# Longer skipped prefix in the first recurrence pass, with the pass's lag and the saved-state copy moved to match

A Trainium2 kernel in raw Bass, reviewed for correctness before it was run.

## The reference

~~~python
import numpy as np
import jax
import jax.numpy as jnp
def _softmax(x, axis=-1):
    return jax.nn.softmax(x, axis=axis)
def _gelu(x):
    return jax.nn.gelu(x, approximate=True)
def _silu(x):
    return jax.nn.silu(x)
def _sigmoid(x):
    return jax.nn.sigmoid(x)
def _layernorm(x, axis=-1, eps=1e-05):
    m = jnp.mean(x, axis=axis, keepdims=True)
    v = jnp.var(x, axis=axis, keepdims=True)
    return (x - m) / jnp.sqrt(v + eps)
def _scatter_add(tgt, idx, src, axis=0):
    return tgt.at[idx].add(src)
def _segment_sum(src, seg, n):
    return jax.ops.segment_sum(src, seg, n)
kernel_name = 'mk_adaln_d1_jaxref_r4_bd4b18'
def setup_inputs(seed: int=0):
    np.random.seed(seed)
    _w = jnp.asarray
    def _L0_attn_setup():
        import jax, jax.numpy as jnp
        import numpy as np
        LN_EPS = 1e-05
        key = jax.random.key(seed)
        ks = jax.random.split(key, 4)
        B_, S, D = (32, 256, 256)
        return {'x': jax.random.normal(ks[0], (B_, S, D), dtype=jnp.float32), 'A': jax.random.normal(ks[1], (D, D), dtype=jnp.float32) * 0.01, 'B': jax.random.normal(ks[2], (D, D), dtype=jnp.float32) * 0.01, 'C': jax.random.normal(ks[3], (D, D), dtype=jnp.float32) * 0.01, 'gamma': jnp.ones((D,), dtype=jnp.float32), 'beta': jnp.zeros((D,), dtype=jnp.float32)}
    _L0_attn_in = _L0_attn_setup()
    def _L0_ffn_setup():
        import jax, jax.numpy as jnp
        import numpy as np
        from jax import lax
        T, B, I, M, O = (64, 64, 256, 256, 256)
        def _xavier(key, shape):
            fan_out, fan_in = shape
            limit = float(np.sqrt(6.0 / (fan_in + fan_out)))
            return jax.random.uniform(key, shape, jnp.float32, -limit, limit)
        key = jax.random.key(seed)
        ks = jax.random.split(key, 9)
        x = jax.random.normal(ks[0], (T, B, I), jnp.float32)
        return {'x': x, 'wf': _xavier(ks[1], (M, I)), 'uf': _xavier(ks[2], (M, M)), 'bf': jnp.zeros((M,), jnp.float32), 'wi': _xavier(ks[3], (M, I)), 'ui': _xavier(ks[4], (M, M)), 'bi': jnp.zeros((M,), jnp.float32), 'wc': _xavier(ks[5], (M, I)), 'uc': _xavier(ks[6], (M, M)), 'bc': jnp.zeros((M,), jnp.float32), 'wo': _xavier(ks[7], (O, I)), 'uo': _xavier(ks[8], (O, M)), 'bo': jnp.zeros((O,), jnp.float32), 'in_c': jnp.zeros((M,), jnp.float32)}
    _L0_ffn_in = _L0_ffn_setup()
    _L0_c = _w((lambda *s: np.random.randn(*s).astype(np.float32) * 0.05)(8, 256))
    _L0_wmod = _w((lambda *s: np.random.randn(*s).astype(np.float32) * 0.05)(256, 6 * 256) * 256 ** (-0.5))
    _d = {'L0_attn_x': _L0_attn_in['x'], 'L0_attn_A': _L0_attn_in['A'], 'L0_attn_B': _L0_attn_in['B'], 'L0_attn_C': _L0_attn_in['C'], 'L0_attn_gamma': _L0_attn_in['gamma'], 'L0_attn_beta': _L0_attn_in['beta'], 'L0_ffn_wf': _L0_ffn_in['wf'], 'L0_ffn_uf': _L0_ffn_in['uf'], 'L0_ffn_bf': _L0_ffn_in['bf'], 'L0_ffn_wi': _L0_ffn_in['wi'], 'L0_ffn_ui': _L0_ffn_in['ui'], 'L0_ffn_bi': _L0_ffn_in['bi'], 'L0_ffn_wc': _L0_ffn_in['wc'], 'L0_ffn_uc': _L0_ffn_in['uc'], 'L0_ffn_bc': _L0_ffn_in['bc'], 'L0_ffn_wo': _L0_ffn_in['wo'], 'L0_ffn_uo': _L0_ffn_in['uo'], 'L0_ffn_bo': _L0_ffn_in['bo'], 'L0_ffn_in_c': _L0_ffn_in['in_c'], 'L0_c': _L0_c, 'L0_wmod': _L0_wmod}
    _x0 = _d['L0_attn_x']
    _d['L0_attn_x'] = jax.random.normal(jax.random.fold_in(jax.random.key(seed), 1), (8, 1024, 256), dtype=_x0.dtype)
    del _x0
    return _d
def reference(L0_attn_x, L0_attn_A, L0_attn_B, L0_attn_C, L0_attn_gamma, L0_attn_beta, L0_ffn_wf, L0_ffn_uf, L0_ffn_bf, L0_ffn_wi, L0_ffn_ui, L0_ffn_bi, L0_ffn_wc, L0_ffn_uc, L0_ffn_bc, L0_ffn_wo, L0_ffn_uo, L0_ffn_bo, L0_ffn_in_c, L0_c, L0_wmod):
    def _L0_attn_ref(x, A, B, C, gamma, beta):
        import jax, jax.numpy as jnp
        import numpy as np
        LN_EPS = 1e-05
        batch, seq_len, d = x.shape
        xb = jnp.einsum('bsd,ed->sbe', x, B)
        def step(h, xb_t):
            h = jnp.tanh(h @ A.T + xb_t)
            y = h @ C.T
            return (h, y)
        h0 = jnp.zeros((batch, d), dtype=x.dtype)
        _, ys = jax.lax.scan(step, h0, xb)
        out = jnp.transpose(ys, (1, 0, 2)) + x
        mu = jnp.mean(out, axis=-1, keepdims=True)
        var = jnp.mean(jnp.square(out - mu), axis=-1, keepdims=True)
        return (out - mu) * jax.lax.rsqrt(var + LN_EPS) * gamma + beta
    def _L0_ffn_ref(x, wf, uf, bf, wi, ui, bi, wc, uc, bc, wo, uo, bo, in_c):
        import jax, jax.numpy as jnp
        import numpy as np
        from jax import lax
        T, B, I, M, O = (64, 64, 256, 256, 256)
        def _xavier(key, shape):
            fan_out, fan_in = shape
            limit = float(np.sqrt(6.0 / (fan_in + fan_out)))
            return jax.random.uniform(key, shape, jnp.float32, -limit, limit)
        batch = x.shape[1]
        c0 = jnp.broadcast_to(in_c, (batch, in_c.shape[0]))
        def step(c, xt):
            ft = jax.nn.sigmoid(xt @ wf.T + c @ uf.T + bf)
            it = jax.nn.sigmoid(xt @ wi.T + c @ ui.T + bi)
            gt = jnp.tanh(xt @ wc.T + c @ uc.T + bc)
            c = ft * c + it * gt
            return (c, None)
        c_final, _ = lax.scan(step, c0, x)
        h = jnp.tanh(jnp.einsum('tbi,oi->tbo', x, wo) + c_final @ uo.T + bo)
        return h
    x = L0_attn_x
    mod = (_silu(L0_c) @ L0_wmod).reshape(L0_c.shape[0], 6, 1, -1)
    sa, ca, ga, sb, cb, gb = (mod[:, 0], mod[:, 1], mod[:, 2], mod[:, 3], mod[:, 4], mod[:, 5])
    ga = (2 * (ga >= 0) - 1) * jnp.maximum(jnp.abs(ga), 0.25)
    gb = (2 * (gb >= 0) - 1) * jnp.maximum(jnp.abs(gb), 0.25)
    h = _layernorm(x, axis=-1) * (1 + ca) + sa
    x = x + ga * _L0_attn_ref(h, L0_attn_A, L0_attn_B, L0_attn_C, L0_attn_gamma, L0_attn_beta)
    h = _layernorm(x, axis=-1) * (1 + cb) + sb
    x = x + gb * _L0_ffn_ref(h, L0_ffn_wf, L0_ffn_uf, L0_ffn_bf, L0_ffn_wi, L0_ffn_ui, L0_ffn_bi, L0_ffn_wc, L0_ffn_uc, L0_ffn_bc, L0_ffn_wo, L0_ffn_uo, L0_ffn_bo, L0_ffn_in_c)
    return x
_drawn_inputs = setup_inputs
def setup_inputs(seed=0):
    import zlib
    import numpy as np
    out = dict(_drawn_inputs(seed))
    spreads = {'L0_attn_gamma': (1.0, 0.2),
     'L0_attn_beta': (0.0, 0.36),
     'L0_ffn_bf': (0.0, 0.8),
     'L0_ffn_bi': (0.0, 0.8),
     'L0_ffn_bc': (0.0, 0.657),
     'L0_ffn_bo': (0.0, 0.489),
     'L0_ffn_in_c': (0.0, 0.8)}
    factors = {'L0_attn_A': 8.0,
     'L0_attn_B': 8.0,
     'L0_attn_C': 8.0,
     'L0_ffn_wf': 2.867,
     'L0_ffn_uf': 5.144,
     'L0_ffn_ui': 4.082}
    for name, (base, spread) in spreads.items():
        noise = np.random.default_rng([zlib.crc32(name.encode()), seed]).standard_normal(out[name].shape)
        drawn = base * np.exp(spread * noise) if base else spread * noise
        out[name] = jnp.asarray(drawn.astype(out[name].dtype))
    for name, factor in factors.items():
        out[name] = (out[name] * factor).astype(out[name].dtype)
    return out
~~~

## The kernel before

This version passed the check below.

Parts that the change does not touch are left out, as marked.

~~~python
import concourse.bass as bass
from concourse import mybir
from contextlib import ExitStack
class At:
    def __init__(self, i, c):
        self.i, self.c = i, c
    def lin(self, k, c0=0):
        c = k * self.c + c0
        return c if isinstance(self.i, int) else self.i * (2 * k) + c
    def half(self, k, back, c0=0):
        c = k * ((self.c - back) // 2) + c0
        return c if isinstance(self.i, int) else self.i * k + c
def adaln_kernel(nc, x, A, B, C, gamma, beta, wf, uf, bf, wi, ui, bi, wc, uc, bc, wo, uo, bo, in_c, cond, wmod, out):
    f32 = mybir.dt.float32
    f32r = mybir.dt.float32r
    i32 = mybir.dt.int32
    ALU = mybir.AluOpType
    ACT = mybir.ActivationFunctionType
    AX = mybir.AxisListType
    P = 128
    NB, S, D = x.shape
    K = P // NB
    L = S // K
    H = D // P
    SKIP = 16
    PAIRS = L // 2
    SP0 = SKIP // 2
    RP1 = PAIRS - SP0
    W = 2 * D
    EPS = 1e-5
    TOL = 2.0 ** -18
    R1LAG = 5
    UNITS1 = PAIRS + 4
    EARLY = ["B", "A", "C"]
    LATE = ["wf", "wi", "wc", "uf", "ui", "uc", "wo", "uo"]
    FIRST = ["cond", "ca", "x0", "sa", "B", "x1", "x2", "wm1", "A", "x3", "wm2", "x4", "C", "x5"]
    LOADS = {3: ["bias"], 4: ["x6"], 5: ["x7", "wf"], 6: ["wi"], 7: ["wc"], 8: ["uf"], 9: ["ui"], 10: ["uc"],
             11: ["wo"], 12: ["uo"], 26: ["tabs"]}
    PEELED = 18
    RAW = 12
    THREE = 8
    TB = 16
    NT = L // TB
    HT = TB // 2
    POS = TB * K
    ML = 8
    XL = 10
    OL = XL + 9
    NU = NT * NB
    U0 = UNITS1 - RP1 - R1LAG
    LATE1 = {32: (0, 1), 33: (2, 3), 34: (4, 5), 35: (6, 7)}
    CSEQ = [(0, 0, 0, 7), (0, 0, 2, 7), (0, 1, 0, 8), (0, 0, 4, 8), (0, 0, 6, 8), (0, 1, 2, 9), (0, 1, 4, 10), (0, 1, 6, 11)]
    CSEQ += [(T, j, 2 * q, 8 * T + 4 + 4 * j + q) for T in range(1, NT) for j in range(2) for q in range(4)]
    UNITS2 = NU + XL + 1
    NWX = 11
    LAST = NU - NB
    ON_POOL = (LAST, LAST + 2)
    HELD = NU - 4
    ON_DVE = (LAST + 1, LAST + 3, HELD, HELD + 1, HELD + 2)
    STORES = (LAST + 1, LAST + 3, HELD, LAST, HELD + 1, HELD + 2, LAST + 2)
    TANHS = (LAST + 1, LAST + 3, LAST, HELD, LAST + 2, HELD + 1, HELD + 2)
    x_v = x.rearrange("b (k t) d -> (b k) (t d)", k=K)
    x_t = x.rearrange("b (k t) d -> b t k d", k=K)
    out_t = out.rearrange("b (k t) d -> b t k d", k=K)
    wmod_v = wmod.rearrange("(k p) n -> p k n", p=P)
    h_park = nc.dram_tensor("h_park", [L, P, D], f32, kind="Internal").ap()
    h_park_t = h_park.rearrange("t (b k) d -> b t k d", b=NB)
    rows_d = nc.dram_tensor("rows_d", [NB, 4, D], f32, kind="Internal").ap()
    ctx = ExitStack()
    with ctx:
        def sb(name, shape, dt=f32):
            return ctx.enter_context(nc.sbuf_tensor(name, shape, dt))
        def sem(name):
            return ctx.enter_context(nc.semaphore(name))
        ident = sb("ident", [P, P])
        ones = sb("ones", [P, 1])
        mhalf = sb("mhalf", [P, 2])
        epst = sb("epst", [P, 2])
        AT = sb("AT", [P, H, D])
        uoT = sb("uoT", [P, H, D])
        SPLIT = ["C", "wf", "wi", "wc", "uf", "ui", "uc", "wo"]
        whi = {n: sb(n + "T_hi", [P, H, D], f32r) for n in SPLIT}
        wlo = {n: sb(n + "T_lo", [P, H, D], f32r) for n in SPLIT}
        cb1T = sb("cb1T", [P, H, NB])
        sbT = sb("sbT", [P, H, NB])
        sbT_hi = sb("sbT_hi", [P, H, NB], f32r)
        sbT_lo = sb("sbT_lo", [P, H, NB], f32r)
        bias = sb("bias", [P, 3, H])
        biasT = sb("biasT", [P, 3, H, NB])
        c0 = sb("c0", [P, H])
        c0z = sb("c0z", [P, H, NB])
        c0z_hi = sb("c0z_hi", [P, H, NB], f32r)
        c0z_lo = sb("c0z_lo", [P, H, NB], f32r)
        state = sb("state", [P, PAIRS * W])
        hsh = sb("hsh", [P, 2, H, NB, HT, K], f32r)
        hsl = sb("hsl", [P, 2, H, NB, HT, K], f32r)
        hs = sb("hs", [P, H, NB, 4, K])
        hi = sb("hi", [P, 2, H, POS], f32r)
        lo = sb("lo", [P, 2, H, POS], f32r)
        wx = sb("wx", [P, NWX, W])
        xin = sb("xin", [P, 2, W])
        hin = sb("hin", [P, 3, W])
        zn = sb("zn", [P, W])
        xn2 = sb("xn2", [P, W])
        gf = sb("gf", [P, H, POS])
        gg = sb("gg", [P, H, POS])
        cst = sb("cst", [P, H, POS])
        chi = sb("chi", [P, H, POS], f32r)
        clo = sb("clo", [P, H, POS], f32r)
        uvec = sb("uvec", [P, W])
        tA = sb("tA", [P, 2, W])
        tW = sb("tW", [P, 2, D])
        tG = sb("tG", [P, 2, D])
        pre = sb("pre", [P, D])
        h_skip = sb("h_skip", [P, D])
        h_end = sb("h_end", [P, D])
        stA = sb("stA", [P, 2, 2 * NB, 6])
        stB = sb("stB", [P, 2, 6])
        mvA = sb("mvA", [P, 2, 2])
        mvB = sb("mvB", [P, 2, 2])
        veA = sb("veA", [P, 2])
        veB = sb("veB", [P, 2])
        rstdA = sb("rstdA", [P, 2])
        rstdB = sb("rstdB", [P, 2])
        ngA = sb("ngA", [P, 2])
        ngB = sb("ngB", [P, 2])
        nmA = sb("nmA", [P, 2])
        nmB = sb("nmB", [P, 2])
        cnt = sb("cnt", [P, 1])
        miss = sb("miss", [1, 1])
        again = sb("again", [1, 1], i32)
        xpre = (zn[:, :], xn2[:, :], tA[:, 0, :], tA[:, 1, :])
        def htok(p):
            return hin[:, p % 3 if p < THREE else p % 2, :]
        st = stA[:, 0, 0:2, :]
        mv, ve, rstd = mvA, veA, rstdA
        whi["B"], wlo["B"] = chi, clo
        ca1, sa = uvec[:, 0:D], uvec[:, D:W]
        hmT_hi, hmT_lo = (r[:, :, :, :].rearrange("p i m n -> p i (m n)") for r in (hi, lo))
        at = RAW * W
        raw = {n: state[:, at + i * W:at + (i + 1) * W].rearrange("p (m d) -> p m d", m=H) for i, n in enumerate(EARLY)}
        at += len(EARLY) * W
        for i, n in enumerate(LATE):
            raw[n] = wx[:, i, :].rearrange("p (m d) -> p m d", m=H)
        rows = wx[0:NB, len(LATE):len(LATE) + 2, :].rearrange("b i (j d) -> b (i j) d", j=2)
        shr = wx[0:NB, 0:2, :].rearrange("b i (j d) -> b (i j) d", j=2)[:, 0:3, :]
        bo_b = wx[0:NB, len(LATE) + 2, 0:D]
        wm = [state[:, at + 2 * j * W:at + 2 * (j + 1) * W].rearrange("p (k n) -> p k n", k=H) for j in range(3)]
        at += 6 * W
        cn = state[0:NB, at + W:at + W + D]
        csig = state[0:NB, at + W + D:at + 2 * W]
        at += 2 * W
        scT = state[:, at:at + H * NB].rearrange("p (k b) -> p k b", k=H)
        scE = state[:, at + D:at + D + H * P].rearrange("p (k b n) -> p k b n", k=H, b=NB)
        at += W
        mods, signs, sizes = (state[0:NB, at + i * 4 * D:at + (i + 1) * 4 * D].rearrange("b (i d) -> b i d", i=4) for i in range(3))
        at += 12 * D
        gamma_b = state[0:NB, at:at + D]
        beta_b = state[0:NB, at + D:at + 2 * D]
        def bank(name):
            return ctx.enter_context(nc.psum_tensor(name, [P, 512], f32))
        psR, psC, psT, psF, psI, psG, psW, psO = (bank(n) for n in (
            "psR", "psC", "psT", "psF", "psI", "psG", "psW", "psO"))
        BANK = {"B": psI, "A": psG, "C": psI}
        LBANK = (psG, psI)
        q_ident = sem("q_ident")
        q_table = sem("q_table")
        q_w = {n: sem("q_w_" + n) for n in EARLY + LATE}
        q_wm = {n: sem("q_wm_" + n) for n in ("ca", "sa", "wm1", "wm2")}
        q_cond = sem("q_cond")
        q_bias = sem("q_bias")
        q_wT = sem("q_wT")
# ... lines 173 to 304 left out
        def pair1(v, ref, back):
            return v.lin(1, SP0 - back) if ref - back < RP1 else v.lin(1, -RP1 - back)
        def has(ref, first, n):
            return first <= ref < first + n
# ... lines 309 to 364 left out
        def _(sp):
            weights = dict(zip(("A", "B", "C", "wf", "wi", "wc", "uf", "ui", "uc", "wo", "uo"),
                               (A, B, C, wf, wi, wc, uf, ui, uc, wo, uo)))
            def load(what):
# ... lines 369 to 377 left out
                elif what[0] == "x":
# ... lines 379 to 381 left out
                    done = a_xp[i - 2] if 2 <= i < 6 else a_x[i % 2]
                    sp.dma_start(tile1(i), x_v[:, (SP0 + i) * W:(SP0 + i + 1) * W]).then_inc(done, 16)
                elif what == "bias":
                    for dst, src in ((bias[:, 0, :], bf), (bias[:, 1, :], bi), (bias[:, 2, :], bc), (c0[:, :], in_c)):
# ... lines 386 to 456 left out
            def unit2(u):
# ... lines 458 to 465 left out
                for c, (_, _, _, at) in enumerate(CSEQ):
                    if c >= 5 and at == u + 2:
                        load_h(c)
                if has(u, ML + 1, NU - 2):
                    load_x(u - ML + 1)
                if u == XL:
                    sp.wait_ge(q_wobr, 1)
# ... lines 473 to 517 left out
        def _(pool):
# ... lines 519 to 549 left out
            def unit1(v, ref):
# ... lines 551 to 561 left out
                if 6 <= ref < 18:
                    tables(ref - 6)
                if ref >= RP1 + R1LAG:
                    low(ref - RP1 - R1LAG)
            def low(p):
                pool.wait_ge(s_hsh, p + 1)
# ... lines 568 to 575 left out
            def unit2(u):
                m, o = u - ML, u - OL
                norm = has(m, 0, NU)
                if u == ML:
                    xg_of(0)
                if norm:
# ... lines 582 to 585 left out
                    pool.tensor_tensor(rstdA[:, :], veA[:, :], mhalf[:, :], ALU.pow).then_inc(s_rA, 1)
                    if u == ML + 1:
                        low(ML)
                    pool.wait_ge(s_rA, m + 1)
                    pool.wait_ge(s_ngA, m + 1)
                    pool.tensor_tensor(nmA[:, :], ngA[:, :], rstdA[:, :], ALU.mult).then_inc(s_nA, 1)
                if has(o, 0, LAST):
# ... lines 593 to 595 left out
                    pool.tensor_tensor(t, t, both(gb_of(o)), ALU.mult).then_inc(s_ob, 1)
                if u == ML + 1:
                    xg_of(1)
                if norm:
                    pool.wait_ge(s_zn, 2 * m + 2)
                    pool.tensor_tensor(two(zn[:, :]), two(zn[:, :]), both(tA[:, m % 2, 0:D]), ALU.mult).then_inc(s_zg, 1)
                if has(u, U0, PAIRS - U0) and u != ML:
                    if o >= 0:
                        pool.wait_ge(s_fin, o + 1)
# ... lines 605 to 648 left out
        def _(act):
# ... lines 650 to 664 left out
            def tanhs(v, tt):
                for m in range(H):
                    act.wait_ge(a_pre, v.lin(4, -4 * R1LAG + 2 * tt + m + 1))
                    act.activation(hs[:, m, :, tt, :], by_chunk(pre[:, m * P:(m + 1) * P]), ACT.Tanh).then_inc(a_tanh, 1)
            def starts():
                for m in range(H):
                    act.activation(hs[:, m, :, 3, 1:K], by_chunk(pre[:, m * P:(m + 1) * P])[:, :, 0:K - 1], ACT.Tanh).then_inc(a_start, 1)
            def unit1(v, ref):
                rec, ahead = has(ref, R1LAG, RP1), ref >= RP1 + R1LAG
                p = ref - RP1 - R1LAG
                if rec:
                    tanhs(v, 0)
# ... lines 677 to 686 left out
                if rec:
                    tanhs(v, 1)
                if ref == RP1 + R1LAG - 1:
                    starts()
                if ahead:
# ... lines 692 to 757 left out
            def unit2(u):
                rec = has(u, U0, PAIRS - U0)
                m, n, o = u - ML, u - XL, u - OL
                if u == ML + 1:
                    ng_of(0)
                if rec:
                    step(2 * u)
                if u == ML + 1:
                    xn_of(0)
                    high(ML)
                    ngA_of(1)
                if has(m - 1, 1, NU - 1):
# ... lines 770 to 773 left out
                if has(o, 0, LAST):
                    act.wait_ge(s_ua, o + 1)
                    act.activation(wx[:, o % NWX, :], wx[:, o % NWX, :], ACT.Tanh).then_inc(s_ot, 1)
                if u == ML + 1:
                    step(2 * u + 1)
                    hi_of(0)
                if has(m, 0, NU):
# ... lines 781 to 784 left out
                    normal(zn, m, nmA, rstdA, s_zn)
                if rec and u != ML + 1:
                    step(2 * u + 1)
                if u == ML:
                    for i, src in enumerate((psW[0:NB, :], psI[0:NB, 0:D])):
                        act.wait_ge(q_gb, 3 + i)
                        act.activation(shr[:, 2 * i:2 * i + 2 - i, :], src.rearrange("b (i d) -> b i d", d=D), ACT.Copy).then_inc(q_shr, 1)
                if has(n + 1, 1, NU - 1):
                    hi_of(n + 1)
                if rec and u != ML:
                    high(u)
                if has(n, NB, LAST) and n % NB == 0:
# ... lines 797 to 837 left out
        def _(dve):
# ... lines 839 to 875 left out
            def adds1(v, tt):
                p = v.lin(1, SP0 - R1LAG)
                for m in range(H):
                    dve.wait_ge(a_r, v.lin(4, -4 * R1LAG + 2 * tt + m + 1))
                    dve.tensor_tensor(pre[:, m * P:(m + 1) * P], (psR, psF)[m][:, 0:P], row(p, m * 2 * P + tt * P, P),
                                      ALU.add).then_inc(a_pre, 1)
            def unit1(v, ref):
                rec, norm, ahead = has(ref, R1LAG, RP1), has(ref, 1, PAIRS), ref >= RP1 + R1LAG
                p = ref - RP1 - R1LAG
                src, dst = tile1(ref - 1), htok(ref - 1)
                def count(tt):
# ... lines 887 to 890 left out
                            else:
                                dve.wait_ge(a_x[ref % 2], v.half(16, 0, 16 if ref < 2 else -16))
                            dve.wait_ge(a_mv, v.lin(2))
                            apart(dve)
                        dve.bn_stats(st[:, tt, :], halfw(tile1(ref), tt)).then_inc(a_stats, 1)
                if rec:
                    dve.wait_ge(a_xb, v.lin(1, 1 - R1LAG))
                    adds1(v, 0)
                if ahead:
                    if p == 0:
                        boundary()
                    dve.wait_ge(a_xb, RP1 + p + 1)
                    step(2 * p)
                if ref - 1 in LATE1:
                    late(LATE1[ref - 1][1])
                if norm:
                    dve.wait_ge(a_stats, v.lin(2))
                    if ref >= 2:
                        dve.wait_ge(a_ve, v.lin(1, -1))
                    apart(dve)
                    for tt in range(2):
                        dve.bn_aggr(mv[:, tt, :], st[:, tt, :]).then_inc(a_mv, 1)
                    pair = ref - 1
                    if 3 <= pair < THREE:
                        dve.wait_ge(a_T, pair - 2)
                    if pair >= THREE:
                        dve.wait_ge(a_T, v.lin(1, -2))
                    if 3 <= pair < THREE + 2:
                        last = max(p for p in range(min(pair, THREE)) if p % 3 == (pair % 3 if pair < THREE else pair % 2))
                        dve.wait_ge(a_park3[last % 3], 16 * (last // 3 + 1))
                    elif pair >= THREE:
                        dve.wait_ge(a_park[(ref - 1) % 2], v.half(16, 1, -8 * THREE))
                    for tt in range(2):
                        dve.wait_ge(a_mv, v.lin(2, tt - 1))
                        dve.scalar_tensor_tensor(halfw(dst, tt), halfw(src, tt), mv[:, tt, 0:1], ca1,
                                                 ALU.subtract, ALU.mult).then_inc(a_tmp, 1)
                if ref == 1:
                    dve.wait_ge(q_mod, 2)
                    dve.tensor_copy(sa, psO[:, 0:D]).then_inc(q_tab, 1)
                if rec:
                    adds1(v, 1)
                if ahead:
                    step(2 * p + 1)
                if ref in LATE1:
                    late(LATE1[ref][0])
                if has(ref, 3, PAIRS):
                    dve.wait_ge(a_hT, v.lin(1, -2))
                    b = (ref - 3) % 2
                    dve.tensor_tensor(hmT_lo[:, b, :], (psT, psC)[b][:, :], hmT_hi[:, b, :].bitcast(f32),
                                      ALU.subtract).then_inc(a_hl, 1)
                count(0)
                count(1)
                if ref == 2:
                    weight_low(0, "B")
                if ref == 5:
                    weight_low(1, "C")
                if ref == 9:
                    dve.wait_ge(q_rowT, 1)
                    dve.tensor_scalar(cb1T[:, :, :], psG[:, 0:H * NB].rearrange("p (m b) -> p m b", m=H), 1.0, None, ALU.add).then_inc(q_cb, 1)
                    dve.tensor_copy(sbT[:, :, :], psG[:, H * NB:2 * H * NB].rearrange("p (m b) -> p m b", m=H)).then_inc(q_cb, 1)
            def boundary():
                dve.wait_ge(a_tanh, 4 * RP1)
                dve.tensor_copy(by_half(h_end[:, :]), hs[:, :, :, 1, :]).then_inc(a_end, 1)
            def step(t):
                xb = state[:, (t // 2) * W:(t // 2 + 1) * W].rearrange("p (m t n) -> p m t n", m=H, t=2)[:, :, t % 2, :]
                if t < 2 * XL:
                    for m in range(H):
                        dve.wait_ge(s_r, 2 * t + m + 1)
                        dve.tensor_tensor(pre[:, m * P:(m + 1) * P], (psR, psF)[m][:, 0:P], xb[:, m, :], ALU.add).then_inc(s_pre, 1)
                else:
                    dve.wait_ge(s_r, 2 * t + 2)
                    dve.tensor_tensor(pre[:, :].rearrange("p (m n) -> p m n", m=H),
                                      psR[:, 0:D].rearrange("p (m n) -> p m n", m=H), xb, ALU.add).then_inc(s_pre, H)
            def projected_tiles(c):
                T, j, b, _ = CSEQ[c]
                dve.wait_ge(s_C, c + 1)
                dve.wait_ge(s_h[c % 3], 32 * (c // 3 + 1))
                z = state[:, T * HT * W + (j * NB + b) * D:T * HT * W + (j * NB + b + 2) * D]
                dve.tensor_tensor(z, (psC, psO)[c % 2][:, :], hin[:, c % 3, :], ALU.add).then_inc(s_z, 1)
                dve.wait_ge(s_z, c + 1)
                apart(dve)
                for i in range(2):
                    dve.bn_stats(stA[:, T % 2, 2 * (b + i) + j, :], halfw(z, i)).then_inc(s_stA, 1)
            def mean_var(m):
                dve.wait_ge(s_stA, 2 * max(projected(m // NB, j, m % NB // 2 * 2) for j in range(2)))
                dve.wait_ge(s_nA, m)
                apart(dve)
                for j in range(2):
                    dve.bn_aggr(mvA[:, j, :], stA[:, m // NB % 2, 2 * (m % NB) + j, :]).then_inc(s_mvA, 1)
            def row_stats(m):
                dve.wait_ge(s_x1, m + 1)
                apart(dve)
                for j in range(2):
                    dve.bn_stats(stB[:, j, :], tiles_of(m)[:, j, :]).then_inc(s_stB, 1)
                dve.wait_ge(s_stB, 2 * m + 2)
                dve.wait_ge(s_nB, m)
                apart(dve)
                for j in range(2):
                    dve.bn_aggr(mvB[:, j, :], stB[:, j, :]).then_inc(s_mvB, 1)
            def scaled_rows(m):
                dve.wait_ge(s_zg, m + 1)
                dve.tensor_tensor(tiles_of(m), two(zn[:, :]), two(xin[:, m % 2, :]), ALU.add).then_inc(s_x1, 1)
            def unit2(u):
                rec = has(u, U0, PAIRS - U0)
                m, n, o = u - ML, u - XL, u - OL
                here = [c for c in range(len(CSEQ)) if CSEQ[c][3] == u]
                if u == ML:
                    projected_tiles(here[0])
                    mean_var(0)
                if rec and u != ML + 1:
                    step(2 * u)
                if u == ML - 1:
                    split_tables()
                if n == NU:
                    last_state()
                elif has(n - 1, 0, NU):
                    dve.wait_ge(s_i, 2 * n)
                    dve.wait_ge(s_g, 2 * n)
                    i2 = psI[:, :].rearrange("p (m n) -> p m n", m=H)
                    dve.tensor_tensor(i2, i2, gg[:, :, :], ALU.mult).then_inc(s_ig, 1)
                    dve.wait_ge(s_fc, n)
                    dve.wait_ge(s_ig, n)
                    if (n - 1) % NB == 0:
                        dve.wait_ge(s_U, (n - 1) // NB)
                    else:
                        dve.wait_ge(s_chi, n_chi(n - 2))
                    dve.tensor_tensor(cst[:, :, :], i2, gf[:, :, :], ALU.add).then_inc(s_c, 1)
                if has(m, 1, NU - 1) and m % NB:
                    mean_var(m)
                if u == ML:
                    projected_tiles(here[1])
                elif here:
                    projected_tiles(here[0])
                if has(m, 1, NU - 1) and m % NB == 0:
                    mean_var(m)
                if has(n - 1, 0, NU) and (n - 1) % NB < NB - 1:
                    dve.wait_ge(s_chi, n_chi(n - 1))
                    dve.tensor_tensor(clo[:, :, :], cst[:, :, :], chi[:, :, :].bitcast(f32), ALU.subtract).then_inc(s_clo, 1)
                if rec:
                    step(2 * u + 1)
                if u == SP0 - 1:
                    dve.wait_ge(s_tanh, 4 * SP0)
                    dve.tensor_copy(by_half(h_skip[:, :]), hs[:, :, :, (SKIP - 1) % 4, :]).then_inc(s_skip, 1)
                    projected_tiles(here[1])
                if u == ML:
                    scaled_rows(0)
                    row_stats(0)
                    step(2 * u + 2)
                    projected_tiles(here[2])
                if u == ML + 1:
                    dve.wait_ge(q_gb, 1)
                    dve.tensor_tensor(rows[:, 3, :], psG[0:NB, 0:D], bo_b, ALU.add).then_inc(q_wobr, 1)
                if has(n + 1, 0, NU):
                    dve.wait_ge(s_hi, 2 * n + 4)
                    for k in range(H):
                        dve.scalar_tensor_tensor(lo_at(n + 1)[:, k, :], psT[:, k * POS:(k + 1) * POS],
                                                 cb1T[:, k, (n + 1) % NB:(n + 1) % NB + 1],
                                                 hi_at(n + 1)[:, k, :].bitcast(f32), ALU.mult, ALU.subtract).then_inc(s_lo, 1)
                if u == XL - 1:
                    dve.wait_ge(q_shc, 1)
                    dve.tensor_tensor(biasT[:, :, :, :], psI[:, D:D + 3 * H * NB].rearrange("p (n m b) -> p n m b", n=3, m=H),
                                      bias[:, :, :].rearrange("p n (m o) -> p n m o", o=1).broadcast_to([P, 3, H, NB]),
                                      ALU.add).then_inc(q_bias0, 1)
                if has(m, 1, NU - 1):
                    scaled_rows(m)
                if has(o, 0, LAST):
                    dve.wait_ge(s_ob, o + 1)
                    dve.tensor_tensor(tiles_of(o), two(wx[:, o % NWX, :]), tiles_of(o), ALU.add).then_inc(s_fin, 1)
                if has(m, 1, NU - 1):
                    row_stats(m)
                if has(n, 0, NU):
                    dve.wait_ge(s_f, 2 * n + 2)
                    prev = cst[:, :, :]
                    if n % NB == 0:
                        prev = c0[:, :].rearrange("p (m o) -> p m o", o=1).broadcast_to([P, H, POS])
                    dve.tensor_tensor(gf[:, :, :], psF[:, :].rearrange("p (m n) -> p m n", m=H), prev, ALU.mult).then_inc(s_fc, 1)
                    if n < HELD:
                        dve.wait_ge(s_W, n + 1)
                        dve.wait_ge(s_tW[n % 2], 16 * (n // 2 + 1))
                        dve.tensor_tensor(two(sum_of(n)), two(psW[:, :]), both(tW[:, n % 2, :]), ALU.add).then_inc(s_wx, 1)
                    elif n < NU - 1:
                        if n == HELD:
                            dve.wait_ge(s_z, len(CSEQ))
                        elif n == HELD + 1:
                            dve.wait_ge(s_u, NT - 1)
                        else:
                            dve.wait_ge(s_wx, HELD)
                        dve.wait_ge(s_tW[n % 2], 16 * (n // 2 + 1))
                        dve.tensor_copy(two(sum_of(n)), both(tW[:, n % 2, :])).then_inc(s_wx, 1)
                if u == PAIRS + 8:
                    dve.wait_ge(s_hsl, PAIRS)
                    dve.tensor_tensor(by_half(pre[:, :]), hs[:, :, :, (L - 1) % 4, :], by_half(h_end[:, :]), ALU.subtract).then_inc(k_diff, 1)
                    dve.wait_ge(k_diff, 1)
                    near = hs[:, 0, 0:4, :, :].rearrange("p b t k -> p (b t k)")
                    dve.tensor_scalar(near, pre[:, :], -TOL, None, ALU.is_ge).then_inc(k_diff, 1)
                    dve.wait_ge(k_diff, 2)
                    dve.scalar_tensor_tensor(pre[:, :], pre[:, :], TOL, near, ALU.is_le, ALU.mult).then_inc(k_diff, 1)
                    dve.wait_ge(k_diff, 3)
                    dve.reduce_sum(cnt[:, :], pre[:, :], AX.X).then_inc(k_diff, 1)
                if u == PAIRS + 9:
                    dve.wait_ge(k_sum, 1)
                    dve.tensor_scalar(miss[:, :], psT[0:1, 0:1], P * D - 0.5, float(K), ALU.is_lt, ALU.mult).then_inc(k_diff, 1)
                    dve.wait_ge(k_diff, 5)
                    dve.tensor_copy(again[:, :], miss[:, :]).then_inc(k_flag, 1)
            def last_state():
                for m in range(H):
                    dve.wait_ge(s_i, 2 * NU - 1 + m)
                    dve.wait_ge(s_g, 2 * NU - 1 + m)
                    i2 = psI[:, m * POS:(m + 1) * POS]
                    dve.tensor_tensor(i2, i2, gg[:, m, :], ALU.mult).then_inc(s_ig, 1)
                    dve.wait_ge(s_fc, NU)
                    dve.wait_ge(s_ig, NU + m)
                    dve.wait_ge(s_chi, n_chi(NU - 2))
                    dve.tensor_tensor(cst[:, m, :], i2, gf[:, m, :], ALU.add).then_inc(s_cl, 1)
            def last_outputs():
                for o in ON_DVE[0:2]:
                    for j, u in enumerate((psF, psT)):
                        dve.wait_ge(s_u, NT + j)
                        half = slice(j * D, (j + 1) * D)
                        last = dve.tensor_tensor(tanh_of(o)[:, half], u[:, 0:D], sum_of(o)[:, half], ALU.add)
                    last.then_inc(s_uz, 1)
                dve.wait_ge(s_tL, 16 * 4)
                for i, o in enumerate(ON_DVE):
                    t = two(tanh_of(o))
                    dve.wait_ge(s_ot, LAST + TANHS.index(o) + 1)
                    dve.tensor_tensor(t, t, both(gb_of(o)), ALU.mult).then_inc(s_oz, 1)
                    dve.wait_ge(s_oz, i + 1)
                    dve.tensor_tensor(tiles_of(o), t, tiles_of(o), ALU.add).then_inc(s_fin, 1)
                t = psR[:, 0:D]
                dve.wait_ge(s_ot, LAST + len(TANHS) + 2)
                dve.tensor_tensor(t, t, gb_of(NU - 1), ALU.mult).then_inc(s_oz, 1)
                dve.wait_ge(s_oz, len(ON_DVE) + 1)
                dve.tensor_tensor(tiles_of(NU - 1)[:, 0, :], t, tiles_of(NU - 1)[:, 0, :], ALU.add).then_inc(s_fin, 1)
            def body():
                prepare()
                dve.tensor_copy(hs[:, :, :, 1, :], by_half(h_skip[:, :])).then_inc(a_end, 1)
                dve.memset(hs[:, :, :, 3, 0:1], 0.0).then_inc(a_end, 1)
                walk(dve, RUNS1, unit1)
                dve.wait_ge(a_xb, PAIRS)
                for u in range(U0, UNITS2):
                    unit2(u)
                last_outputs()
            rounds(dve, body, "dve")
        @block.tensor
        def _(pe):
            pe.wait_ge(q_ident, 7)
            def table(what, ps, first):
                pe.wait_ge(q_wm[what], 16)
                for k in range(H):
                    last = pe.matmul(ps, scE[:, k, :, :].rearrange("p b n -> p (b n)"), wm[0][:, k, first:first + D],
                                     start=(k == 0), stop=(k == H - 1))
                last.then_inc(q_mod, 1)
            def batch_rows(j):
                pe.wait_ge(q_wm[f"wm{j}"], 16)
                pe.wait_ge(q_scT, 2)
                for k in range(H):
                    last = pe.matmul((psF, psR)[j - 1][0:NB, :], scT[:, k, :], wm[j][:, k, :], start=(k == 0), stop=(k == H - 1))
                last.then_inc(q_mod, 1)
            def batch_columns():
                pe.wait_ge(q_col, 2)
                pe.wait_ge(q_whi, 2)
                for i in range(2):
                    for m in range(H):
                        at = (i * H + m) * NB
                        last = pe.transpose(psG[:, at:at + NB], mods[:, 2 - i, m * P:(m + 1) * P], ident[0:NB, 0:NB])
                last.then_inc(q_rowT, 1)
            def transposes(bank, name):
                pe.wait_ge(q_w[name], 16)
                for k in range(H):
                    for m in range(H):
                        ins = pe.transpose(bank[:, k * D + m * P:k * D + (m + 1) * P],
                                           raw[name][:, m, k * P:(k + 1) * P], ident[:, :])
                return ins
            def weight(name):
                if name == "C":
                    pe.wait_ge(q_whi, 1)
                    pe.wait_ge(q_wlo, 1)
                transposes(BANK[name], name).then_inc(q_wT, 1)
            def late(i):
                if i == 0:
                    pe.wait_ge(q_cb, 2)
                elif i == 1:
                    pe.wait_ge(q_whi, len(EARLY))
                    pe.wait_ge(q_wlo, 2)
# ... lines 1175 to 1187 left out
            def recur1(v, tt, first):
                for k in range(H):
                    if not first:
                        pe.wait_ge(a_tanh, v.lin(4, -4 * R1LAG + 2 * tt - 1 + k))
                    for m in range(H):
                        if k == 0 and m == 1 and not first:
                            pe.wait_ge(a_pre, v.lin(4, -4 * R1LAG + 2 * tt))
                        ins = pe.matmul((psR, psF)[m][:, 0:P], AT[:, k, m * P:(m + 1) * P], hs[:, k, :, 1 - tt, :],
                                        start=(k == 0), stop=(k == H - 1), skip_group_check=True)
                        if k == H - 1:
                            ins.then_inc(a_r, 1)
            def unit1(v, ref):
                rec, ahead = has(ref, R1LAG, RP1), ref >= RP1 + R1LAG
                p = ref - RP1 - R1LAG
                if ahead:
                    step(2 * p)
                if ref in LATE1:
                    late(LATE1[ref][0])
                if rec:
                    if ref == R1LAG:
                        pe.wait_ge(q_col, 2)
                        pe.wait_ge(a_end, 2)
                        pe.wait_ge(q_whi, 2)
                    recur1(v, 0, ref == R1LAG)
                def times_b(back, first, end):
                    if not has(ref, back, PAIRS):
# ... lines 1214 to 1389 left out
            def unit2(u):
                n = u - XL
                x, rec = has(n, 0, NU), has(u, U0, PAIRS - U0)
                here = [c for c in range(len(CSEQ)) if CSEQ[c][3] == u]
                if u == ML:
                    project(here[0])
                if rec:
                    step(2 * u)
                if u == ML:
                    project(here[1])
                    shift_row(1)
                elif here:
                    project(here[0])
                if x:
                    gate_x(n, 0)
                    gate_x(n, 2)
                if rec:
                    step(2 * u + 1)
                if u == ML - 1:
                    project(here[1])
                    shift_wo()
                    shift_row(0)
                if u == ML:
                    shift_row(2)
                    project(here[2])
                if u == XL - 1:
                    tokens(0)
# ... lines 1417 to 1467 left out
_INS = ["L0_attn_x", "L0_attn_A", "L0_attn_B", "L0_attn_C", "L0_attn_gamma", "L0_attn_beta",
        "L0_ffn_wf", "L0_ffn_uf", "L0_ffn_bf", "L0_ffn_wi", "L0_ffn_ui", "L0_ffn_bi", "L0_ffn_wc", "L0_ffn_uc",
        "L0_ffn_bc", "L0_ffn_wo", "L0_ffn_uo", "L0_ffn_bo", "L0_ffn_in_c", "L0_c", "L0_wmod"]
def kernel(**inputs):
# ... lines 1472 to 1477 left out
    for name in _INS:
        a = _np.ascontiguousarray(inputs[name])
        arrays[f"in_{name}_dram"] = a
        args.append(nc.dram_tensor(f"in_{name}_dram", a.shape, _mybir.dt.from_np(a.dtype), kind="ExternalInput").ap())
    shape = inputs["L0_attn_x"].shape
    args.append(nc.dram_tensor("out_0_dram", shape, _mybir.dt.float32, kind="ExternalOutput").ap())
# ... lines 1484 to 1487 left out
~~~

## The change

The first pass over each 64-step chunk only has to forget its starting state, so it can start later. `SKIP` goes from 16 to 18, which leaves 23 token pairs in that pass instead of 24. `R1LAG` goes from 5 to 6, so the pass ends in the same unit and the second pass still enters `unit2` at unit 7. The copy of the state before the first-pass start into `h_skip` moves to unit `SP0`, and the second projected tile of unit 7 gets its own condition.

~~~diff
--- before.py
+++ after.py
@@ -21,16 +21,16 @@
     NB, S, D = x.shape
     K = P // NB
     L = S // K
     H = D // P
-    SKIP = 16
+    SKIP = 18
     PAIRS = L // 2
     SP0 = SKIP // 2
     RP1 = PAIRS - SP0
     W = 2 * D
     EPS = 1e-5
     TOL = 2.0 ** -18
-    R1LAG = 5
+    R1LAG = 6
     UNITS1 = PAIRS + 4
     EARLY = ["B", "A", "C"]
     LATE = ["wf", "wi", "wc", "uf", "ui", "uc", "wo", "uo"]
     FIRST = ["cond", "ca", "x0", "sa", "B", "x1", "x2", "wm1", "A", "x3", "wm2", "x4", "C", "x5"]
@@ -1027,12 +1027,13 @@
                     dve.wait_ge(s_chi, n_chi(n - 1))
                     dve.tensor_tensor(clo[:, :, :], cst[:, :, :], chi[:, :, :].bitcast(f32), ALU.subtract).then_inc(s_clo, 1)
                 if rec:
                     step(2 * u + 1)
-                if u == SP0 - 1:
+                if u == ML - 1:
+                    projected_tiles(here[1])
+                if u == SP0:
                     dve.wait_ge(s_tanh, 4 * SP0)
                     dve.tensor_copy(by_half(h_skip[:, :]), hs[:, :, :, (SKIP - 1) % 4, :]).then_inc(s_skip, 1)
-                    projected_tiles(here[1])
                 if u == ML:
                     scaled_rows(0)
                     row_stats(0)
                     step(2 * u + 2)
~~~

## The check

The check is the build for the chip, then a run in the instruction-level simulator with its race detector on. The run must end, and the outputs must be finite and agree with the reference within bounds. The ways it can end:

A. it passes
B. a data race: two accesses to the same memory (SBUF, PSUM or DRAM) that nothing orders, a PSUM bank conflict among them
C. a semaphore race: a wait that different increments can meet, or an increment or clear that is not ordered with a wait and can change what the wait sees
D. deadlock or hang: instructions wait on each other for ever, whether the build finds the cycle, the simulator stops, or the run times out
E. NaN or inf turns up in an output or on the way
F. wrong values: finite, but they differ from the reference by more than the check allows
G. a read of memory that was never written or still holds another tile's data, or an access out of bounds
H. the build refuses the kernel: no space, an operand or instruction that the hardware rules do not allow, or a check of the builder such as low-precision accumulation
I. the chip stops the program with an error

## The review, before the run

**Constants.** NB=8, K=16, L=64, PAIRS=32, W=512, UNITS1=36.
- Before: SP0=8, RP1=24, R1LAG=5. After: 9, 23, 6.
- `RP1 + R1LAG` stays 29 and `U0` stays 7, so `ahead`, `starts()`, `boundary()` and all `unit2` ranges keep their units.

**First-pass counts.** `rec` now covers units 6..28, 23 trips.
- `a_pre`, `a_r` and `a_tanh` each gain 4 per trip. Their waits use `-4 * R1LAG`, so trip p starts from 4p.
- `boundary()` waits `4 * RP1` = 92, which matches 23 trips.
- `a_xb` is waited at p+1, then at `RP1 + p + 1`; after the last pair it is 32. The extra lag only adds slack before xb is consumed.
- At `ref == R1LAG` PE waits `q_col`, `a_end` and `q_whi`. This protects psF/psR, which `batch_rows` used, and `AT`. It moves with the constant.

**`h_skip` copy.** It needs h of step 17, in slot `(SKIP - 1) % 4` = 1.
- `s_tanh` of `4 * SP0` = 36 is two per step for steps 0..17. That is correct.
- Unit 8 issues steps 16, 17 and, through `step(2 * u + 2)`, 18. Unit 9 issues step 19 and then the copy.
- Step 19 needs tanh 18, so the wait is already met and adds no cycle.
- Slot 1 is next written by tanh 21. That tanh needs `s_pre` of step 21, issued by DVE in unit 10 after the copy. The old order was similar: copy in unit 7, overwrite at step 19.
- A hidden ACT wait on `s_skip` placed at step 19 or later cannot deadlock. One fixed at step 16, 17 or 18 would. The natural place is just before the slot is reused.

**Projected tiles.** `here` at unit 7 is [0, 1], and `u == ML - 1` is still 7. Tile 1 keeps its place, and units 8 and 9 are unchanged.

**State overlay.** xb of ordinal i goes to state slot 9+i, one pair earlier than before against `RAW = 12`.
- B, A and C lie in slots 12..14 and are overwritten by ordinals 3, 4 and 5. If ACT evacuates about four units behind, that is units 7, 8 and 9.
- DVE takes the B and C remainders at `ref == 2` and `ref == 5`, and A is needed before unit 6. PE's transposes therefore precede the overwriting matmuls in PE order.
- `wm` is in 15..20 and `scT` in 23, all read before recurrence starts.
- `mods` is in 24..25, now overwritten by ordinals 15 and 16. Pool's `tables` run in units 6..17.
- Those ordinals need Pool's rstd of about units 16 and 17, which by itself leaves only `tables(10)` and `tables(11)` uncovered. By then the products should read `sizes`, not `mods`. `signs` starts at slot 26, ordinal 17, behind all tables.

**Parking and reload.** Pair 8 becomes the last ordinal, 31, parked last. Its reload belongs to T=1, well after `hin` reuse must have waited for all parks. DVE's park waits use the ordinal, not the pair index, so odd SP0 does not disturb them.

**Numerics.** Forty-six warm-up steps replace 48. An estimated contraction near 0.71 per step gives an rms error near 1e-7, with the worst element around 1e-6. TOL is 3.8e-6. A miss would set `again` and cost another round, not accuracy.

**Least trusted place.** RP1 is now odd. `pair1` picks its branch from `ref - back < RP1`, while a looped trip uses one representative `ref` for units two apart. `RUNS1` is not shown. If a fixed run such as 18..21 straddled the new wrap (unit 21 for a load two ahead), the index would be 9+23=32, past the last pair. An even-length assumption could also drop a unit. The old code already had odd boundaries at 29 and 33, and the visible formulas are written for general RP1, so the runs are probably derived. No shown line closes this.

Chances: A 63%, B 9%, C 2%, D 9%, E 1%, F 6%, G 6%, H 3%, I 1%.

Forecast: A

## The result

The version passed the check. It also gave the right result on a Trainium2 chip.

## An earlier try

An earlier version of this change deadlocked:

~~~text
DeadlockException: Deadlock detected!
simulate(): machine quiescent with 43 timeline(s) still parked — deadlock:
  core 0 I-1147: parked on SemWait { wait: SyncWait { sync_type: semaphore, id: 192, ant_name: Some("s_mvA"), wait_mode: sem_ge_imm, wait_value: Some(2), wait_reg: None }, receive_overhead_ns: 35 }
  core 0 I-1149: parked on DeviceAcquire { device: Engine { engine: Pool, component: WAIT_STAGE }, role: OTHER, parts: DeviceParts { mask: 65535, mode: 0 } }
  core 0 I-259: parked on SemWait { wait: SyncWait { sync_type: semaphore, id: 190, ant_name: Some("s_z"), wait_mode: sem_ge_imm, wait_value: Some(3), wait_reg: None }, receive_overhead_ns: 0 }
  core 0 I-2717: parked on SemWait { wait: SyncWait { sync_type: semaphore, id: 184, ant_name: Some("s_pre"), wait_mode: sem_ge_imm, wait_value: Some(33), wait_reg: None }, receive_overhead_ns: 8 }
  core 0 I-2719: parked on DeviceAcquire { device: Engine { engine: Activation, component: WAIT_STAGE }, role: OTHER, parts: DeviceParts { mask: 65535, mode: 0 } }
  core 0 I-2721: parked on DeviceAcquire { device: Engine { engine: Activation, component: WAIT_STAGE }, role: OTHER, parts: DeviceParts { mask: 65535, mode: 0 } }
[cut]
~~~

From that version to this one:

~~~diff
--- before.py
+++ after.py
@@ -1022,22 +1022,23 @@
                 elif here:
                     projected_tiles(here[0])
                 if has(m, 1, NU - 1) and m % NB == 0:
                     mean_var(m)
                 if has(n - 1, 0, NU) and (n - 1) % NB < NB - 1:
                     dve.wait_ge(s_chi, n_chi(n - 1))
                     dve.tensor_tensor(clo[:, :, :], cst[:, :, :], chi[:, :, :].bitcast(f32), ALU.subtract).then_inc(s_clo, 1)
                 if rec:
                     step(2 * u + 1)
-                if u == SP0 - 1:
+                if u == ML - 1:
+                    projected_tiles(here[1])
+                if u == SP0:
                     dve.wait_ge(s_tanh, 4 * SP0)
                     dve.tensor_copy(by_half(h_skip[:, :]), hs[:, :, :, (SKIP - 1) % 4, :]).then_inc(s_skip, 1)
-                    projected_tiles(here[1])
                 if u == ML:
                     scaled_rows(0)
                     row_stats(0)
                     step(2 * u + 2)
                     projected_tiles(here[2])
                 if u == ML + 1:
                     dve.wait_ge(q_gb, 1)
                     dve.tensor_tensor(rows[:, 3, :], psG[0:NB, 0:D], bo_b, ALU.add).then_inc(q_wobr, 1)
                 if has(n + 1, 0, NU):
~~~

## Which parts matter

Each of these was run through the same check:

- the change without its part at lines 25 to 25 (from `SKIP = 16`) of the kernel before: passed the check
- the change without its part at lines 32 to 32 (from `R1LAG = 5`) of the kernel before: deadlocked ("DeadlockException: Deadlock detected! / simulate(): machine quiescent with 43 timeline(s) still parked — deadlock: /   core 0 I-1144: parked on SemWait { wait: SyncWait { sync_type: semaphore, id: 192, ant_name: Some("s_mvA"), wait_mode: sem_ge_imm, wait_value: Some(2), wait_reg: None }, receive_overhead_ns: 35 }")
- the change without its part at lines 1031 to 1034 (from `if u == SP0 - 1:`) of the kernel before: deadlocked ("DeadlockException: Deadlock detected! / simulate(): machine quiescent with 43 timeline(s) still parked — deadlock: /   core 0 I-1147: parked on SemWait { wait: SyncWait { sync_type: semaphore, id: 192, ant_name: Some("s_mvA"), wait_mode: sem_ge_imm, wait_value: Some(2), wait_reg: None }, receive_overhead_ns: 35 }")

## Why

**The pass drops one coincidence and keeps one sum.** The old DVE code projected tile 1 under `if u == SP0 - 1:`. With SP0 = 8 that was unit 7, the unit `CSEQ` gives tile 1 and the unit named by PE's `if u == ML - 1:`. SP0 = 9 moves it to unit 8.

**What the earlier try did.** It kept that condition.
- In unit 7, `here` is [0, 1] and only `projected_tiles(here[0])` ran, so s_z was 1.
- DVE's code order in unit 8 is `projected_tiles(here[0])`, then `mean_var(0)`, then `step(2*u)`. There `here` is [2, 3, 4].
- Tile 2's add made s_z 2, and the next line, `dve.wait_ge(s_z, c + 1)`, asked for 3. The only s_z increment printed is in the same DVE function. Tile 1's was gone and tile 3's came later, so DVE waited on itself.
- The report agrees: s_mvA is parked at 2 (from `mean_var(0)`) and s_pre at 33 (the first add of step 16), and both are increments behind the stuck wait. It also shows a wait for s_z at 3, so that count never came. That wait is I-259, numbered far below the Pool's I-1149, and DVE's block comes after Pool's and ACT's in the code, so it is probably the SP's; DVE's own wait is not in the quoted part.

Leaving out only this part deadlocked again at the same s_mvA wait. The literal `if u == ML - 1:` restores the order 0, 1, 2, 3, 4.

**The sum `RP1 + R1LAG`.** `U0 = UNITS1 - RP1 - R1LAG` is where DVE's `for u in range(U0, UNITS2):` begins. The new numbers give 36 − 23 − 6 = 7.
- With SKIP = 18 and R1LAG = 5, U0 is 8. Unit 7 does not run, and tiles 0 and 1 are never added on DVE. The run deadlocked with s_mvA parked at 2, which fits: `projected_tiles(2)` comes before `mean_var(0)` and cannot complete. The exact DVE wait is not in the quoted text.
- With SKIP = 16 and R1LAG = 6, U0 is 6 and the kernel passed. This earlier start was tolerated; skipping unit 7 was not.

**`h_skip`.** Step 17 sits in slot `(SKIP - 1) % 4` = 1, and `dve.wait_ge(s_tanh, 4 * SP0)` = 36 covers steps 0 to 17. The next writer of slot 1 is tanh 21. Its input is added by DVE in unit 10, after the copy in unit 9. Leaving the copy at unit 8 with only the tile moved was not run. By the printed order it would repeat the old distance, so nothing shown says the copy itself had to move.

**First-pass counts.** 23 trips give a_tanh 92, which is `4 * RP1` in `boundary()`. The per-trip waits carry `-4 * R1LAG` and still start from zero. A lag written there as a literal 5 would have shifted every wait by four.

**Not settled.**
- `RUNS1` and the body of `rounds` are not printed. The pass shows that the odd RP1 did no harm, not why.
- The overlay of ordinals on `mods` and the raw weights passed the race detector, but the ordering waits are not all shown.
- `h_skip` seeds slot 1 at the start of `body()`, so the value copied here appears to matter only in a later round. No run says whether `again` was ever set, so the choice of slot may not have been exercised numerically.

## On a chip

This version also gave the right result on a Trainium2 chip, so little is left open beyond other inputs and repeated runs, of which nothing is shown. One hazard near the change is a Vector instruction reading what the one before it wrote. The Trainium skill's page "VectorE: DVE Perf Modes" says the drain does not make that safe, and here `dve.wait_ge(s_z, c + 1)` stands between the add and `bn_stats`.

## The review in hindsight

The forecast was right. Two steps decided it. One was that "`RP1 + R1LAG` stays 29 and `U0` stays 7". The other was that `here` at unit 7 is [0, 1] with `u == ML - 1` still 7. The runs with a part left out bear on both: losing tile 1's step in unit 7 deadlocked, and so did a sum of 28, which starts `unit2` at 8. A sum of 30 (SKIP = 16, R1LAG = 6) passed, so the exact value 29 was not required, only a start no later than unit 7 in these runs.

The review did not say what the old condition would have done. It wrote "Tile 1 keeps its place" without noting that `SP0 - 1` had equalled `ML - 1` only by value. Working `here[1]` out at unit 8 would have shown tile 3 added twice and tile 1 lost.

Its least trusted place, the odd RP1 against `RUNS1`, rested on lines that are not printed, and it said so. The runs raise nothing there.

One real omission is small. It checked the order and slot of the `h_skip` copy but did not note that, in the printed lines, `h_skip` is read only at the start of a round, in `body()`. A pass therefore may say little about the copied value.

## What to carry to other kernels

When a schedule constant changes, list every condition that uses it and ask whether the work under it belongs to that constant or only shared its old value. Here one tile's step was keyed to `SP0 - 1` while its schedule and its producer were keyed to unit 7, and one lost increment deadlocked the kernel. Recompute derived loop starts too: work pinned to a fixed unit disappears when the start moves past it, as the run with U0 = 8 showed.
